# A change to a kernel

A Trainium2 kernel in raw Bass. Each change is traced through the code before it is run; then its result is given, and at the end why.

## The inputs

From the reference program:

~~~python
kernel_name = 'mk_gnn_preln_d4_gnn_r32_cd4fd2'
~~~

The reference program's inputs, by name, type and shape:

~~~text
x: float32 [3125, 64]
src: int32 [53125]
dst: int32 [53125]
edge_attr_64: float32 [53125, 64]
edge_weight: float32 [53125]
L1_gnn_W: float32 [64, 64]
L1_gnn_b: float32 [64]
L2_gnn_W_self: float32 [64, 64]
L2_gnn_W_neigh: float32 [64, 64]
L3_gnn_msg_W1: float32 [192, 128]
L3_gnn_msg_b1: float32 [128]
L3_gnn_msg_W2: float32 [128, 64]
L3_gnn_msg_b2: float32 [64]
L3_gnn_node_W1: float32 [128, 128]
L3_gnn_node_b1: float32 [128]
L3_gnn_node_W2: float32 [128, 64]
L3_gnn_node_b2: float32 [64]
L3_gnn_ln_scale: float32 [64]
L3_gnn_ln_offset: float32 [64]
~~~

## The kernel

This version passes the check below. Parts that the changes do not touch are left out, as marked.

~~~python
from contextlib import ExitStack
import concourse.bass as bass
from concourse import mybir
F32 = mybir.dt.float32
F16 = mybir.dt.float16
BF16 = mybir.dt.bfloat16
I32 = mybir.dt.int32
ALU = mybir.AluOpType
ACT = mybir.ActivationFunctionType
AX = mybir.AxisListType
N = 3125
E = 53125
D = 64
HID = 128
P = 128
NC = -(-N // P)
# ... lines 17 to 21 left out
G = 4
Q = 4
IT = T // (G * Q)
ROUNDS = -(-NC // 4)
# ... lines 26 to 34 left out
PC = NC * PW
PS = 8
# ... lines 37 to 45 left out
TK = T + KC
NOWHERE = 4000
NO_KEY = 512
GW = 42
RP = 3 * GW
SPAN = 4 * P
HIGH = -(-N // SPAN)
# ... lines 53 to 56 left out
SCALE = 1024.0
# ... lines 58 to 64 left out
IT1 = 12
NB = (T - IT1 * Q * G) // (2 * PS)
# ... lines 67 to 70 left out
SUMS1 = Q * IT1 + PS * NB
# ... lines 72 to 90 left out
GP = 125
PASS_DEG, PASS_L0, PASS_L1, PASS_L2, PASS_L3 = 0, 1, 4, 5, 6
NPASS = 7
def general_path(nc, sem, base_row, x, src, dst, edge_attr, edge_weight, w1, b1, w2s, w2n, mw1, mb1, mw2, mb2,
                 nw1, nb1, nw2, nb2, ln_scale, ln_offset, out):
    with ExitStack() as ctx:
        def sb(name, shape, dt=F32):
            return ctx.enter_context(nc.sbuf_tensor(name, shape, dt))
# ... lines 99 to 106 left out
        drel = sb("general_drel", [P, 4 * P])
        src_i = sb("general_src_i", [P, 4 * P], I32)
        wcol = sb("general_wcol", [P, 4 * P])
        ident = sb("general_ident", [P, P])
# ... lines 111 to 123 left out
        mb1_sb = sb("general_mb1_sb", [HID, 1])
        mw2_sb = sb("general_mw2_sb", [HID, D])
# ... lines 126 to 130 left out
        b1_bc = sb("general_b1_bc", [P, D])
# ... lines 132 to 142 left out
        deg = sb("general_deg", [GP, NC, 2])
# ... lines 144 to 160 left out
        hid_t = sb("general_hid_t", [HID, 2, G * P])
        msg = sb("general_msg", [P, 2, G, D])
        big = ctx.enter_context(nc.psum_tensor("general_big", [P, 4, 512], F32))
        seg = ctx.enter_context(nc.psum_tensor("general_seg", [P, 4, 512], F32))
        big_nodes = big[:, :, :].rearrange("p a b -> p (a b)")[0:GP, 0:NC * D].rearrange("p (c d) -> p c d", d=D)
        ld_edges, ld_x, ld_w = sem("ld_edges"), sem("ld_x"), sem("ld_w")
        fills = sem("fills")
        pads = sem("pads")
# ... lines 169 to 172 left out
        seg_done = [sem(f"seg_done{q}") for q in range(Q)]
# ... lines 174 to 180 left out
        hid_ready = [sem(f"hid_ready{r}") for r in range(2)]
        msg_done = [sem(f"msg_done{r}") for r in range(2)]
        msg_ready = [sem(f"msg_ready{r}") for r in range(2)]
        acc_step = sem("acc_step")
        dve_chain = sem("dve_chain")
        pool_chain = sem("pool_chain")
        acc_cleared = sem("acc_cleared")
# ... lines 188 to 191 left out
        ev = sem
# ... lines 193 to 353 left out
        def on_tensor(pe):
# ... lines 355 to 442 left out
            with pe.Fori(0, IT) as it:
                for s in range(Q + 3):
# ... lines 445 to 476 left out
                    if s >= 3:
# ... lines 478 to 485 left out
                        op.then_inc(seg_done[q], 1)
            pe.wait_ge(acc_step, Q * G + NPASS * T)
# ... lines 488 to 502 left out
        def on_vector(dve):
            dve.sem_inc(acc_step, Q * G)
# ... lines 505 to 531 left out
            def edge_pass(n, weighted=False, acc=acc_t, rows=D, l3=False):
                with dve.Fori(0, IT) as it:
                    for q in range(Q):
                        base = it * (Q * G) + q * G
                        dve.wait_ge(seg_done[q], 1 + n * IT + it)
# ... lines 537 to 547 left out
                    for q in range(Q):
# ... lines 549 to 553 left out
                        dve.wait_ge(seg_done[q], 1 + n * IT + it + 1)
                        for j in range(G):
                            dve.wait_ge(acc_step, Q * G + n * T + base + j)
                            window = acc[:, bass.ds(nodes[j], W)]
                            dve.tensor_tensor(window, window, seg[0:rows, bank, j * W:(j + 1) * W], ALU.add).then_inc(acc_step, 1)
            dve.wait_ge(ld_edges, 9 * 16)
            dve.tensor_copy(src_t[:, :, :], raw_src[:, :, :]).then_inc(ev("src_t_ready"), 1)
            dve.tensor_tensor(drel_t[:, :, :], raw_dst[:, :, :], raw_dst[:, :, 0:1].broadcast_to([P, 4, P]), ALU.subtract).then_inc(ev("drel_t_ready"), 1)
            dve.wait_ge(ev("cols_ps"), 3)
            dve.tensor_copy(drel[:, :], big[:, 0, :]).then_inc(ev("edge_cols"), 1)
# ... lines 564 to 567 left out
            dve.tensor_copy(w2s_t[:, :], big[0:D, 3, 0:D]).then_inc(ev("w2_t"), 1)
            dve.tensor_copy(w2n_t[:, :], big[0:D, 3, D:2 * D]).then_inc(ev("w2_t"), 1)
            dve.wait_ge(ev("w2_t"), 2)
            dve.wait_ge(ld_x, 16)
            dve.wait_ge(fills, 7)
# ... lines 573 to 575 left out
            dve.wait_ge(ev("deg_ps"), 1)
# ... lines 577 to 610 left out
            dve.wait_ge(ev("sum_ps3"), 1)
            dve.wait_ge(table_stored, 16 * 4)
            dve.tensor_tensor(cur[:, :, :], cur[:, :, :], big_nodes, ALU.add).then_inc(ev("conv1_in"), 1)
            for k in range(ROUNDS):
                chunks = min(4, NC - 4 * k)
                dve.wait_ge(ev("conv1_ps"), k + 1)
                dve.tensor_copy(h_t[:, 4 * k:4 * k + chunks, :],
                                seg[0:D, k % 4, 0:chunks * GP].rearrange("d (c p) -> d c p", p=GP)).then_inc(ev("conv1_t"), 1)
# ... lines 619 to 626 left out
            dve.sem_inc(ev("h_L2"), 1)
# ... lines 628 to 632 left out
            dve.wait_ge(ev("neigh_out"), 1)
# ... lines 634 to 650 left out
def dense_path(nc, sem, base_row, pair_row, x, src, dst, edge_attr, edge_weight, w1, b1, w2s, w2n, mw1, mb1, mw2, mb2,
               nw1, nb1, nw2, nb2, ln_scale, ln_offset, out):
    with ExitStack() as ctx:
        def sb(name, shape, dt=F32):
            return ctx.enter_context(nc.sbuf_tensor(name, shape, dt))
# ... lines 656 to 663 left out
        def carve(phase, n):
            at = carved[phase]
            carved[phase] = at + n
            assert at + n <= NC * AW // 2
            return a_words[:, at:at + n]
# ... lines 669 to 680 left out
        drel = sb("drel", [P, TK])
        src_i = sb("src_i", [P, TK], I32)
        wcol = sb("wcol", [P, TK])
        ident = sb("ident", [P, P])
# ... lines 685 to 688 left out
        iota_r = sb("iota_r", [P, PC], F16)
# ... lines 690 to 695 left out
        w2_t = sb("w2_t", [2 * D, D])
        b1_bc = sb("b1_bc", [P, D])
# ... lines 698 to 705 left out
        deg = sb("deg", [P, NC, 4])
# ... lines 707 to 723 left out
        nb = h_nb[:, :, 0:D]
# ... lines 725 to 741 left out
        assert keys_at // 2 + THR <= KEYS and N + GW <= NPAD <= KEYS and RP <= P
# ... lines 743 to 754 left out
        X = carve("l3", Q * G * 2 * D).rearrange("p (q j d) -> p q j d", q=Q, j=G)
        onehot3 = carve("l3", Q * G * GW).rearrange("p (q j w) -> p q j w", q=Q, j=G)
        onehot_t = carve("l3", Q * G * P // 2)[0:RP, :].bitcast(BF16).rearrange("p (q e) -> p q e", q=Q)
# ... lines 758 to 765 stand in the diff
        keys = carve("l3", NM * P // 2).bitcast(F16).rearrange("p (u e) -> p u e", u=NM)
        hot_low = carve("l3", NM * 2 * P).bitcast(F16).rearrange("p (u m e) -> p u m e", u=NM, m=4)
        chunk_of = carve("l3", NM * (HIGH + 1)).rearrange("p (u s) -> p u s", u=NM)[:, :, 0:HIGH]
        picked = carve("l3", HIGH * D).rearrange("p (s f) -> p s f", f=D)
        iota_4 = carve("l3", 4)
        y1_t = carve("l3", 4 * P)
        squares = carve("l3", D)
        mw1_se = carve("l3", HID)
# ... lines 774 to 781 stand in the diff
        nb2_bc = carve("l3", D)
        scale_bc = carve("l3", D)
        offset_bc = carve("l3", D)
# ... lines 785 to 812 left out
        big = ctx.enter_context(nc.psum_tensor("big", [P, 4, 512], F32))
        seg = ctx.enter_context(nc.psum_tensor("seg", [P, 4, 512], F32))
        big_nodes = big[:, :, :].rearrange("p a b -> p (a b)")[:, 0:NC * D].rearrange("p (c d) -> p c d", d=D)
        banks = [big[:, b, :] for b in range(4)] + [seg[:, b, :] for b in range(4)]
        ld_edges, ld_x, ld_w, ld_l3 = sem("dense_ld_edges"), sem("dense_ld_x"), sem("dense_ld_w"), sem("ld_l3")
        fills = sem("dense_fills")
        pads = sem("dense_pads")
# ... lines 820 to 827 left out
        seg_done = [sem(f"seg_done{q}") for q in range(Q)]
# ... lines 829 to 835 left out
        hid_ready = [sem(f"hid_ready{r}") for r in range(2)]
        msg_done = [sem(f"msg_done{r}") for r in range(2)]
        msg_ready = [sem(f"msg_ready{r}") for r in range(2)]
        acc_step = sem("acc_step")
# ... lines 840 to 844 left out
        ev = sem
# ... lines 846 to 863 left out
        def load_rows(eng, raw, flat):
            raw = raw.rearrange("p (c e) -> p c e", e=P)
            eng.dma_start(raw[:, 0:3, :], flat[0:3 * P * P].rearrange("(c p e) -> p c e", p=P, e=P)).then_inc(ld_edges, 16)
            eng.dma_start(raw[0:FULL - 3 * P, 3, :], flat[3 * P * P:FULL * P].rearrange("(p e) -> p e", e=P)).then_inc(ld_edges, 16)
            eng.dma_start(raw[FULL - 3 * P:T - 3 * P, 3, 0:TAIL], flat[FULL * P:E].rearrange("(p e) -> p e", p=1)).then_inc(ld_edges, 16)
# ... lines 869 to 873 left out
        def load_edges(sp):
            sp.wait_ge(pads, 4)
            load_rows(sp, raw_dst, dst)
            load_rows(sp, raw_src, src)
            for c in range(4):
                groups = min(P // G, GROUPS - c * P // G)
                sp.dma_start(group_base[0:groups * G, c:c + 1],
                             bass.AP(dst.tensor, c * P * P, [[G * P, groups], [0, G], [1, 1]]),
                             allow_slow_non_contiguous=True).then_inc(ld_edges, 16)
            sp.dma_start(xs[:, 0:NC - 1, :], x[0:(NC - 1) * P, :].rearrange("(c p) d -> p c d", p=P)).then_inc(ld_x, 16)
            sp.wait_ge(ev("x_padded"), 1)
            sp.dma_start(xs[0:LASTN, NC - 1, :], x[(NC - 1) * P:N, :]).then_inc(ld_x, 16)
            for a, b in ((w1_sb[0:D, :], w1), (w1_sb[D:2 * D, :], w1), (w2_cat[:, 0:D], w2n), (w2_cat[:, D:2 * D], w2s),
                         (b1_bc[:, :], b1.partition_broadcast(P))):
                sp.dma_start(a, b).then_inc(ld_w, 16)
        def early_done(eng):
            eng.wait_ge(ld_edges, 13 * 16)
            eng.wait_ge(bases_loaded, 8 * 16)
            eng.wait_ge(ld_x, 32)
            eng.wait_ge(ld_w, 16 * 5)
            eng.wait_ge(fills, FILLS)
        def load_bases(act):
            act.wait_ge(pads, 4)
# ... lines 897 to 906 left out
            act.wait_ge(fills, FILLS - 1)
            nc.scalar.copy(st_d[:, 0:1], ones[:, :]).then_inc(fills, 1)
        def on_sync(sp):
            for many, rows, flat in ((1, drel_16, drel_flat), (2, low_16, low_flat)):
                sp.wait_ge(ev("rows_16_ready"), many)
# ... lines 912 to 920 left out
            sp.wait_ge(ev("spilled"), 16)
            for k in range(ROUNDS):
# ... lines 923 to 929 stand in the diff
            sp.dma_start(mw1_r, mw1[D:2 * D, :]).then_inc(ev("mw1_r_loaded"), 16)
            for a, b in ((mw1_se[0:D, :], mw1[0:D, :]), (mw1_se[D:2 * D, :], mw1[2 * D:3 * D, :]),
                         (mb1_sb, mb1.rearrange("(p a) -> p a", a=1)), (mw2_sb, mw2),
                         (nw1_ah[0:D, :], nw1[D:2 * D, :]), (nw1_ah[D:2 * D, :], nw1[0:D, :]),
# ... lines 934 to 940 stand in the diff
            def load_keys(m, tile, u):
                sp.wait_ge(senders_ready, m + 1)
                sp.dma_start(keys[:, u, :], low_flat[bass.ds(tile * P, P)].partition_broadcast(P)).then_inc(keys_loaded[u], 16)
# ... lines 944 to 947 left out
            def edge_loads(it, q, base, edges):
                sp.wait_ge(hid_done[q % 2], 1 + 2 * it + q // 2)
                if edges == G * P:
                    sp.dma_start(X[:, q, :, D:2 * D],
                                 edge_attr[bass.ds(base * P, G * P), :].rearrange("(j e) d -> e j d", e=P)).then_inc(edges_loaded[q], 16)
# ... lines 953 to 959 left out
                sp.dma_start(drel_bc[:, q, :], drel_flat[bass.ds(base * P, G * P)].partition_broadcast(RP)).then_inc(drel_loaded[q], 16)
            def node_loads(q, base):
                node = load_nodes(sp, base_row, base, 1, N - 1)[0]
                sp.dma_start(prw[:, q, :], pr_table[bass.ds(node, GW), :].rearrange("r (k h) -> (r k) h", k=3)).then_inc(prw_loaded[q], 16)
            sp.wait_ge(drel_stored, 64)
            sp.wait_ge(ev("x_cleared"), 1)
# ... lines 966 to 994 left out
        def pad_edges(pool):
            pool.memset(raw_dst[:, 3 * P:4 * P], NOWHERE).then_inc(pads, 1)
            pool.memset(raw_src[:, 3 * P:4 * P], 0).then_inc(pads, 1)
            pool.memset(raw_w[:, 3 * P:4 * P], 0.0).then_inc(pads, 1)
            pool.memset(group_base, 0)
            pool.memset(pair_base, 0)
            pool.memset(next_base, NOWHERE).then_inc(pads, 1)
            pool.memset(xs[:, NC - 1, :], 0.0).then_inc(ev("x_padded"), 1)
            pool.memset(ident[:, :], 0.0).then_inc(ev("ident_cleared"), 1)
            pool.wait_ge(ev("ident_cleared"), 1)
            pool.affine_select(out=ident[:, :], in_=ident[:, :], compare_op=ALU.not_equal, fill=1.0,
                               base=0, pattern=[[-1, P]], channel_multiplier=1).then_inc(fills, 1)
            for tile, pattern, per_partition in (
                    (starts, [[SUB, THR]], 0), (iota_p[:, :], [[1, 1]], 1), (iota_8[:, :, :], [[1, P], [0, 8]], 0),
                    (iota_43[:, :], [[1, 1]], 43), (iota_r[:, :], [[1, PC]], 0), (chunk_start[:, :], [[P, NC]], 0)):
                pool.iota(tile, pattern, base=0, channel_multiplier=per_partition,
                          allow_small_or_imprecise_dtypes=True).then_inc(fills, 1)
            pool.memset(ones[:, :], 1.0).then_inc(fills, 1)
            pool.memset(hot_l[:, 1, :, :], 0.0).then_inc(fills, 1)
        def on_gpsimd(pool):
# ... lines 1015 to 1019 left out
            def gathers(g, row, slot_free):
                pool.wait_ge(table_stored, 32 * (g + 1))
                with pool.Fori(0, (IT1, IT)[g]) as it:
                    for q in range(Q):
                        pool.wait_ge(idx_ready[q], g * IT1 + it + 1)
# ... lines 1025 to 1032 left out
            def rows_summed(it, q):
                pool.wait_ge(seg_done[q], 1 + it)
            def rows_transposed(it, q):
                pool.wait_ge(transposed[q % 2], 1 + 2 * it + q // 2)
            pool.wait_ge(ld_edges, 13 * 16)
# ... lines 1038 to 1061 left out
            def chunk_distance(c):
                firsts = load_nodes(pool, first_row, c * SUBS, SUBS, T)
                pool.wait_ge(hot_d_ready, c)
                for u in range(SUBS):
                    pool.tensor_tensor(rel[:, u * KS:(u + 1) * KS], dst_c[:, bass.ds(firsts[u], KS)],
                                       chunk_start[:, bass.ds(c, 1)].broadcast_to([P, KS]), ALU.subtract).then_inc(ev("rel_ready"), 1)
                pool.wait_ge(hot_d_used, c)
                for u in range(SUBS):
                    pool.tensor_copy(w_near[:, u * KS:(u + 1) * KS, :], w_parts[:, bass.ds(firsts[u], KS), :]).then_inc(ev("w_near_ready"), 1)
            chunk_distance(0)
            with pool.Fori(1, NC) as c:
                chunk_distance(c)
# ... lines 1074 to 1083 stand in the diff
            peeled = NODES_LAG
            def one_step(it, s, first, last):
                for lag, f in stages:
                    if first <= s - lag < last:
                        f(it + (s - lag) // Q, (s - lag) % Q)
            for s in range(peeled * Q):
                one_step(0, s, 0, GROUPS)
            with eng.Fori(peeled, IT) as it:
                for s in range(Q):
                    one_step(it, s, -longest, Q)
            for s in range(longest):
                one_step(IT, s, -longest, 0)
                between(s)
        def nodes_done(it, q, at):
            return q == at and not (isinstance(it, int) and it < NODES_LAG)
        def copy_idx(it, q):
            nc.scalar.copy(idx[:, q, :], src_i[:, bass.ds(it * (Q * G) + q * G, G)]).then_inc(idx_ready[q], 1)
        def on_scalar(act):
            for free in x_t_ready + hid_ready + msg_ready:
                act.sem_inc(free, 1)
            act.sem_inc(window_kept, 4)
            act.wait_ge(ld_edges, 13 * 16)
            nc.scalar.copy(dst_t, raw_dst).then_inc(ev("dst_t_ready"), 1)
            act.wait_ge(ev("drel_t_ready"), 1)
            nc.scalar.copy(drel_16, drel_t).then_inc(ev("rows_16_ready"), 1)
# ... lines 1109 to 1111 left out
            act.wait_ge(ev("src_low_ready"), 1)
            nc.scalar.copy(low_16, src_low).then_inc(ev("rows_16_ready"), 1)
# ... lines 1114 to 1117 left out
            nc.scalar.copy(w2_t[:, :], banks[7][:, 0:D]).then_inc(ev("edge_cols"), 1)
            act.wait_ge(ev("centred0"), 1)
            nc.scalar.activation(cur[:, :, :], total, ACT.Square).then_inc(ev("squares0"), 1)
            act.wait_ge(ev("edges_cleared"), 1)
            def keep_windows(it, degrees):
                bases = load_nodes(act, pair_row, it * PS, PS, N - 1)
                for k in range(PS):
                    act.wait_ge(window_built, it * PS + (PS + 1 + k))
                    act.wait_ge(window_kept, it * PS + (k + 4))
                    nc.scalar.copy(A[:, :, bass.ds(bases[k], PW)],
                                   big[:, k % 4, 0:PC].rearrange("p (s d) -> p s d", d=PW)).then_inc(window_kept, 1)
                    if degrees and k == PS - 2:
                        act.wait_ge(hot_d_used, it)
                        nc.scalar.copy(deg[:, bass.ds(it - 1, 1), :], seg[:, 0:1, 0:4]).then_inc(ev("deg_kept"), 1)
# ... lines 1132 to 1136 left out
            def copy_turned2(k):
                n = min(4, NC - 4 * k) * P
                act.wait_ge(ev("h_ps_L2"), k + 1)
# ... lines 1140 to 1149 stand in the diff
                    act.wait_ge(ev("sums_ps"), n * ROUNDS + k + 1)
                    if n * ROUNDS + k >= 2:
                        act.wait_ge(ev("sums_nodes"), n * ROUNDS + k - 1)
                    nc.scalar.activation(sums_t[:, k % 2, 0:cols], seg[:, 2 + k % 2, 0:cols], ACT.Copy,
                                         scale=1.0 / SCALE).then_inc(ev("sums_t"), 1)
# ... lines 1155 to 1161 left out
            for k in range(ROUNDS):
                n = min(4, NC - 4 * k) * P
                act.wait_ge(ev("conv1_ps"), k + 1)
                nc.scalar.copy(acc_t[:, 4 * k * P:4 * k * P + n], seg[0:D, k % 2, 0:n]).then_inc(ev("conv1_t"), 1)
            def next_idx1(it, q):
                act.wait_ge(seg_done[q], 1 + it)
# ... lines 1168 to 1183 left out
            for q in range(Q):
                act.wait_ge(seg_done[q], 1 + IT1)
# ... lines 1186 to 1190 left out
            def copy_h(k):
                n = min(4, NC - 4 * k) * P
                act.wait_ge(ev("h_ps_L3"), k + 1)
                nc.scalar.copy(acc_mem[:, 4 * k * P:4 * k * P + n], seg[:, k % 4, 0:n]).then_inc(ev("h_t_L3"), 1)
# ... lines 1195 to 1205 left out
                copy_h(k)
            pr_high(3)
            for k in range(ROUNDS):
# ... lines 1209 to 1216 stand in the diff
                act.wait_ge(transposed[q % 2], 1 + 2 * it + q // 2)
                copy_idx(it, q)
            def copy_rows(it, q):
                r, k = q % 2, it * 2 + q // 2
                act.wait_ge(transposed[r], k + 3)
                act.wait_ge(hid_done[r], k + 2)
                nc.scalar.copy(x_t[:, r, :], big[:, r, :]).then_inc(x_t_ready[r], 1)
# ... lines 1224 to 1237 stand in the diff
            for free in seg_done + hid_done + msg_done:
                pe.sem_inc(free, 1)
            for free in hid_done:
# ... lines 1241 to 1245 left out
            pe.wait_ge(fills, FILLS)
            def turn_rows0(b, t, name):
                pe.wait_ge(ev(name + "_ready"), 1)
                for c in range(4):
                    op = nc.tensor.transpose(banks[b][:, c * P:(c + 1) * P], t[:, c * P:(c + 1) * P], ident[:, :])
# ... lines 1251 to 1264 left out
            pe.wait_ge(ld_w, 16 * 5)
            pe.wait_ge(ev("ranges_ready"), 1)
            nc.tensor.transpose(banks[7][:, 0:D], w2_cat[:, :], ident[0:D, 0:D]).then_inc(ev("w2_ps"), 1)
# ... lines 1268 to 1300 left out
            def turn2(k):
# ... lines 1302 to 1306 left out
                op.then_inc(ev("h_ps_L2"), 1)
# ... lines 1308 to 1313 left out
            def dense_sums(n):
# ... lines 1315 to 1318 left out
                def turn_round(k):
                    pe.wait_ge(ev("sums_t"), n * ROUNDS + k + 1)
                    if n == 3 and k >= 4:
                        pe.wait_ge(ev("rows2_read"), k - 3)
# ... lines 1323 to 1382 left out
            def apply_block(b, buf, q, early):
                if q == 0:
                    pe.wait_ge(window_kept, (b + ITB) * PS + (PS + 4))
                    pe.wait_ge(acc_step, sums_added((b + 1) * Q))
# ... lines 1387 to 1394 left out
            def group_sums(g):
# ... lines 1396 to 1398 left out
                if g >= 2:
                    pe.wait_ge(acc_step, sums_added(sum_step(g - 2) + ADD_LAG) + 1)
                for j in range(G):
                    side = j % 2 * D
                    op = nc.tensor.matmul(seg[side:side + D, q % 2, 0:GW], row1(q, j), onehot1[q][:, j, :],
                                          start=(j < 2), stop=(j >= G - 2))
                op.then_inc(seg_done[q], 1)
# ... lines 1406 to 1412 left out
            for q in range(Q):
                apply_block(NB - 1, (NB - 1) % 2, q, False)
                if q == 1:
                    pe.wait_ge(acc_step, Q + SUMS1 - PS)
                    conv1_late(0, (9, 10, SIDE + 9, SIDE + 10, 11))
            pe.wait_ge(acc_step, Q + SUMS1)
            conv1_late(1, range(SIDE + 11, NC))
            dense_sums(3)
            for k in range(ROUNDS - 2, ROUNDS):
# ... lines 1422 to 1428 stand in the diff
                for k in ks:
                    if k >= 4:
                        pe.wait_ge(ev("h_t_L3"), k - 3)
                    for c in range(4 * k, min(4 * k + 4, NC)):
                        op = nc.tensor.transpose(seg[:, k % 4, (c % 4) * P:(c % 4 + 1) * P], h_nb[:, c, :], ident[:, :])
                    op.then_inc(ev("h_ps_L3"), 1)
                for k in ks:
# ... lines 1436 to 1438 left out
                    else:
                        pe.wait_ge(ev("rows2_read"), min(k + 4, ROUNDS - 1))
                    for c in range(4 * k, min(4 * k + 4, NC)):
# ... lines 1442 to 1448 stand in the diff
                u = MADE.index(q)
                pe.wait_ge(senders_ready, it * NM + (u + NM + 1))
# ... lines 1451 to 1461 left out
            def node_hidden(it, q):
# ... lines 1463 to 1465 left out
                pe.wait_ge(acc_step, it * Q + (Q + SUMS1 - 2 * Q))
                pe.wait_ge(ev("node_weights_ready"), 1)
                nc.tensor.matmul(made[:, 0:P], nw1_ah, acc_mem[:, bass.ds(it * P - NODES_LAG * P, P)],
                                 start=True, stop=True).then_inc(ev("y1_ps"), 1)
            def turn_rows(it, q):
                r, k = q % 2, it * 2 + q // 2
                if q in MADE:
                    pe.wait_ge(gathered[q], it * (16 * G - 16) + (16 * G * IT1 + 16 * G - 16))
                    pe.wait_ge(rows_chosen, it * NM + (MADE.index(q) + 2))
                else:
                    pe.wait_ge(gathered[q], (it + (IT1 + 1)) * (16 * G))
                pe.wait_ge(edges_loaded[q], (it + 1) * 16)
                pe.wait_ge(x_t_ready[r], k + 1)
                for j in range(G):
                    op = nc.tensor.transpose(big[:, r, j * P:(j + 1) * P], X[:, q, j, :], ident[:, :])
                op.then_inc(transposed[r], 1)
            def hidden_sums(it, q):
                r, k = q % 2, it * 2 + q // 2
                pe.wait_ge(x_t_ready[r], k + 2)
                pe.wait_ge(hid_ready[r], k + 1)
                pe.wait_ge(onehot_t_ready[q], it + 1)
                pe.wait_ge(prw_loaded[q], (it + 1) * 16)
# ... lines 1488 to 1512 stand in the diff
            pe.wait_ge(ev("y1_ready"), last.start + 1)
            for c in range(4):
                op = nc.tensor.matmul(big[:, 0, c * D:(c + 1) * D], y1_t[:, c * P:(c + 1) * P], nw2_sb, start=True, stop=True)
            op.then_inc(ev("y1_used"), 1)
        def on_vector(dve):
            dve.sem_inc(acc_step, Q)
# ... lines 1519 to 1525 left out
            def per_feature(v):
                return v.rearrange("p (a d) -> p a d", a=1).broadcast_to([P, NC, D])
# ... lines 1528 to 1543 left out
            def weighted_hots1(it, q):
                dve.wait_ge(seg_done[q], it + 1)
                for j in range(G):
                    t = it * (Q * G) + (q * G + j)
                    op = dve.tensor_scalar(onehot1[q][:, j, :], iota_r[:, 0:GW], drel[:, bass.ds(t, 1)], wcol[:, bass.ds(t, 1)],
# ... lines 1549 to 1557 stand in the diff
                dve.wait_ge(seg_done[q], it + (2 + n * IT1))
                dve.wait_ge(acc_step, steps_done)
                window = (acc_mem, acc_t)[n][:, bass.ds(node, GW)]
                dve.tensor_tensor(window, window, sums, ALU.add).then_inc(acc_step, 1)
            def weighted_lanes(b, h):
                it = b + ITB
                tiles = bass.ds(b * (2 * PS) + (T1 + 8 * h), 8)
# ... lines 1565 to 1567 left out
                for m, part in enumerate((mantissa_hi, mantissa_lo)):
                    op = dve.tensor_tensor(hot_l1[:, h, m, :, :], lanes1,
                                           part[:, tiles].rearrange("p (a k) -> p a k", a=1).broadcast_to([P, P, 8]), ALU.mult)
                op.then_inc(lanes_ready, 1)
            def weighted_hots(b, q):
                it = b + ITB
                for k in (2 * q, 2 * q + 1):
                    dve.wait_ge(window_built, it * PS + (k + 5))
                    for j, (low, high) in enumerate(SUBWIN):
                        t = b * (2 * PS) + (T1 + 2 * k + j)
                        wide = NC * (high - low)
                        op = dve.tensor_scalar(hot_r1[:, 2 * (k % 4) + j, 0:wide], iota_r[:, 0:wide], key_r[:, bass.ds(t, 1)],
                                               scale1[:, bass.ds(t, 1)], ALU.is_equal, ALU.mult)
                    op.then_inc(hot_r_ready, 1)
            def add_pairs(b, buf, half, steps_done):
                nodes = load_nodes(dve, pair_row, b * PS + (T1 // 2 + 4 * half), 4, N - 1)
                dve.wait_ge(ev("applied"), b + 1)
                for i in range(4):
                    k = 4 * half + i
                    dve.wait_ge(acc_step, steps_done + i)
                    window = acc_mem[:, bass.ds(nodes[i], PW)]
                    dve.tensor_tensor(window, window, seg[:, 2 + buf, k * PW:(k + 1) * PW], ALU.add).then_inc(acc_step, 1)
            def early_nodes(b, buf):
# ... lines 1591 to 1599 left out
                bias = b1_bc.rearrange("p (a d) -> p a d", a=1).broadcast_to([P, 2, D])
# ... lines 1601 to 1625 left out
            def senders(it, q):
# ... lines 1627 to 1639 left out
            def node_step(it, j, op):
                op.then_inc(ev("node_steps"), 1)
                dve.wait_ge(ev("node_steps"), it * NODE_STEPS + (j - NODES_LAG * NODE_STEPS))
            def node_norm(it, q):
# ... lines 1644 to 1646 left out
                node_step(it, 3, dve.tensor_reduce(st_c[:, bass.ds(it - NODES_LAG, 1)], squares, AX.X, ALU.add))
                node_step(it, 4, dve.tensor_tensor(node_of(nb, it), node_of(nb, it), one_node(scale_bc), ALU.mult))
                node_step(it, 5, dve.tensor_tensor(node_of(xs, it), node_of(xs, it), node_of(hs, it), ALU.add))
                node_step(it, 6, dve.tensor_tensor(node_of(xs, it), node_of(xs, it), one_node(offset_bc), ALU.add))
            def choose_rows(it, q):
# ... lines 1652 to 1656 left out
                dve.tensor_scalar(chunk_of[:, u, :], iota_r[:, 0:HIGH], src_high[:, bass.ds(t, 1)], None, ALU.is_equal).then_inc(ev("chunk_found"), 1)
                dve.wait_ge(ev("chunk_found"), m + 1)
                dve.wait_ge(rows_made, m + (NM + 1))
                dve.tensor_tensor(picked, made.rearrange("p (s f) -> p s f", f=D),
                                  chunk_of[:, u, :].rearrange("p (s a) -> p s a", a=1).broadcast_to([P, HIGH, D]), ALU.mult).then_inc(ev("picked"), 1)
                dve.wait_ge(ev("picked"), m + 1)
                dve.wait_ge(transposed[q % 2], 1 + 2 * it + q // 2)
                op = dve.tensor_reduce(X[:, q, 2, 0:D], picked.rearrange("p s f -> p f s"), AX.X, ALU.add)
                if nodes_done(it, q, 1):
                    op = node_step(it, 1, dve.tensor_tensor(node_of(nb, it), node_rows.rearrange("p (a d) -> p a d", a=1), one_node(nb2_bc), ALU.add))
                    dve.sem_inc(rows_chosen, 1)
# ... lines 1668 to 1678 stand in the diff
                dve.tensor_scalar(onehot_t[:, q, :], drel_bc[:, q, :], row_of[0:RP, 0:1], None, ALU.is_equal).then_inc(onehot_t_ready[q], 1)
            dve.wait_ge(ld_edges, 13 * 16)
            dve.wait_ge(bases_loaded, 8 * 16)
            dve.wait_ge(fills, FILLS)
            def rows_of(v):
                return v.rearrange("p (c e) -> p c e", e=P)
            def per_tile(v):
                return v.rearrange("p (c a) -> p c a", a=1).broadcast_to([P, 4, P])
# ... lines 1687 to 1695 left out
            dve.tensor_scalar(src_low, raw_src, SPAN - 1, None, ALU.bitwise_and).then_inc(ev("src_low_ready"), 1)
# ... lines 1697 to 1700 left out
            dve.wait_ge(ld_x, 32)
# ... lines 1702 to 1716 left out
            def window_hots(it, degrees):
                for h in range(2):
                    dve.wait_ge(window_built, it * PS + (5 + 4 * h))
                    same_as(hot_l[:, h, :, :], key_l[:, bass.ds(it * (2 * PS) + 8 * h, 8)], P, 8)
                    same_as(hot_b[:, h, :, :], key_b[:, bass.ds(it * PS + 4 * h, 4)], NC, 4).then_inc(lanes_ready, 1)
# ... lines 1722 to 1734 left out
            dve.wait_ge(ev("squares0"), 1)
# ... lines 1736 to 1877 left out
            def third_norm(k):
                cols = slice(4 * k, min(4 * k + 4, NC))
                dve.wait_ge(ev("turn2_used"), k + 1)
                dve.tensor_tensor(xs[:, cols, :], xs[:, cols, :], round_rows(k)[:, 0:cols.stop - cols.start, :], ALU.add).then_inc(ev("rows2_read"), 1)
                dve.wait_ge(ev("rows2_read"), k + 1)
# ... lines 1883 to 1906 left out
            dve.sem_inc(ev("h_parts_ready"), 1)
            link(dve.tensor_scalar(src_high.bitcast(I32), src_i[:, 0:T], 9, None, ALU.logical_shift_right))
            link(dve.tensor_copy(src_high, src_high.bitcast(I32)))
            for k in range(ROUNDS + 1):
# ... lines 1911 to 1914 left out
                if k:
                    cols = slice(4 * k - 4, min(4 * k, NC))
                    dve.wait_ge(ev("pr_middle"), k)
# ... lines 1918 to 1924 stand in the diff
                invsqrt(st_b[:, cols], st_a[:, cols], st_d[:, cols])
            def scaled_out(part):
                cols = OUTS[part]
                link(dve.tensor_tensor(nb[:, cols, :], nb[:, cols, :], per_node(st_b)[:, cols, :], ALU.mult))
                dve.tensor_tensor(xs[:, cols, :], xs[:, cols, :], nb[:, cols, :], ALU.add).then_inc(ev("out_ready"), 1)
            def last_nodes(v):
                return v.rearrange("p (a d) -> p a d", a=1).broadcast_to([P, 4, D])
# ... lines 1932 to 1938 left out
            for weights, many in ((nw2_sb, HID), (nb2_bc, P)):
                link(dve.tensor_reduce(st_a[0:many, 0:1], weights, AX.X, ALU.add))
# ... lines 1941 to 1948 stand in the diff
            cols = OUTS[1]
            dve.wait_ge(ev("y1_used"), 1)
            link(dve.tensor_tensor(nb[:, cols, :], big[:, 0, 0:4 * D].rearrange("p (c d) -> p c d", d=D), last_nodes(nb2_bc), ALU.add))
            link(dve.tensor_tensor(cur[:, cols, :], nb[:, cols, :], nb[:, cols, :], ALU.mult))
            link(dve.tensor_reduce(st_c[:, cols], cur[:, cols, :], AX.X, ALU.add))
            link(dve.tensor_tensor(nb[:, cols, :], nb[:, cols, :], last_nodes(scale_bc), ALU.mult))
            last_norm(1)
            scaled_out(1)
# ... lines 1957 to 1964 stand in the diff
        sems = {}
        def sem(name):
# ... lines 1967 to 2030 left out
        def _(dve):
# ... lines 2032 to 2047 left out
            dve.tensor_scalar(same[:, 0, T - 1:T], base_row[:, T1 - G:T1 - G + 1], PW - 0.5 - (SIDE * P - GW), None, ALU.add).then_inc(base_steps, 1)
            dve.wait_ge(base_steps, 12)
            dve.tensor_scalar(same[:, 0, :], same[:, 0, :], PW - 0.5, None, ALU.is_gt).then_inc(base_steps, 1)
            dve.tensor_scalar(same[:, 3, :], same[:, 3, :], GW - 0.5, None, ALU.is_gt).then_inc(base_steps, 1)
# ... lines 2052 to 2081 left out
~~~

## The check

Each version is built for the chip and then run in the instruction-level simulator with its race detector on. The run must end, and the outputs must be finite and agree with the reference within bounds. A version can fail by a data race, a semaphore race, a deadlock, NaN or inf, wrong values, a read of memory that it has not written, or a refusal by the build. The simulator fills memory that was never written with NaN and refuses most reads of bytes that still belong to an earlier tile.

## Change 1, to the kernel above

~~~diff
--- before.py
+++ after.py
@@ -758,8 +758,9 @@
         drel_bc = carve("l3", Q * G * P // 2)[0:RP, :].bitcast(F16).rearrange("p (q e) -> p q e", q=Q)
         prw = carve("l3", Q * HID // 2)[0:RP, :].bitcast(BF16).rearrange("p (q h) -> p q h", q=Q)
         x_t = carve("l3", 2 * G * P).rearrange("p (r e) -> p r e", r=2)
-        hid_t = carve("l3", 2 * G * P).rearrange("p (r e) -> p r e", r=2)
-        msg = carve("l3", Q * G * D).rearrange("p (q j d) -> p q j d", q=Q, j=G)
+        hid_t = carve("l3", Q * G * P).rearrange("p (q e) -> p q e", q=Q)
+        msg_t = carve("l3", G * P)
+        msg = carve("l3", Q * G * D).rearrange("p (h j r d) -> p h j r d", h=Q // 2, j=G, r=2)
         pr_parts = carve("l3", NC * 3 * HID // 2).bitcast(BF16).rearrange("p (c k h) -> p c k h", k=3, h=HID)
         pr_rest = carve("l3", NC * HID).rearrange("p (c h) -> p c h", h=HID)
         h_parts = carve("l3", NC * D).bitcast(F16).rearrange("p (k c f) -> p k c f", k=2, f=D)
@@ -774,8 +775,7 @@
         mw1_r = carve("l3", HID)[D:2 * D, :]
         mb1_sb = carve("l3", 1)
         mw2_sb = carve("l3", D)
-        mb2_bc = carve("l3", G * D)
-        mb2_below = carve("l3", G * D)
+        mb2_sb = carve("l3", 1)
         nw1_ah = carve("l3", HID)
         nb1_sb = carve("l3", 1)
         nw2_sb = carve("l3", D)
@@ -923,7 +923,6 @@
                 cols = slice(4 * k * P, min(4 * (k + 1) * P, WIDE))
                 sp.dma_start(A[:, SS:NC, cols], spill[:, :, cols]).then_inc(ev(f"reloaded{k}"), 16)
             sp.wait_ge(ev("parts_ready"), len(PIECES) + 2 * ROUNDS + 3)
-            sp.dma_start(b1_bc[:, :], mb2.partition_broadcast(P)).then_inc(ev("ld_b2"), 16)
             sp.wait_ge(table_ready, 3)
             sp.dma_start(table_nodes[:, HALVES[0], :], hs[:, HALVES[0], :]).then_inc(table_stored, 16)
             sp.wait_ge(ev("adjacency_over"), 1)
@@ -934,7 +933,7 @@
                          (nb1_sb, nb1.rearrange("(p a) -> p a", a=1)), (nw2_sb, nw2),
                          (nb2_bc, nb2.partition_broadcast(P)),
                          (scale_bc, ln_scale.partition_broadcast(P)), (offset_bc, ln_offset.partition_broadcast(P)),
-                         *((mb2_bc[:, j * D:(j + 1) * D], mb2.partition_broadcast(P)) for j in range(G))):
+                         *((mb2_sb[r * D:(r + 1) * D, :], mb2.rearrange("(p a) -> p a", a=1)) for r in range(2))):
                 sp.dma_start(a, b).then_inc(ld_l3, 16)
             sp.wait_ge(table_ready, 4)
             sp.dma_start(table_nodes[:, HALVES[1], :], hs[:, HALVES[1], :]).then_inc(table_stored, 16)
@@ -1074,10 +1073,17 @@
             pool.wait_ge(ev("sums_nodes"), 3 * ROUNDS)
             pool.memset(acc_mem[D:2 * D, 0:NPAD], 0.0).then_inc(ev("lower_cleared"), 1)
             gathers(0, row1, rows_summed)
+            def clear_sums(k):
+                pool.wait_ge(ev("h_ps_L2"), k + 1)
+                pool.memset(nb[:, 4 * k:min(4 * k + 4, NC), :], 0.0).then_inc(ev("sums_cleared"), 1)
+            for k in range(4):
+                clear_sums(k)
             pool.wait_ge(ev("adjacency_over"), 1)
             pool.memset(X[:, Q - 1, :, :], 0.0).then_inc(ev("x_cleared"), 1)
             pool.iota(iota_4, [[P, 4]], base=0, channel_multiplier=1, allow_small_or_imprecise_dtypes=True).then_inc(ev("chooser_ready"), 1)
             pool.wait_ge(ev("x_cleared"), 1)
+            for k in range(4, ROUNDS):
+                clear_sums(k)
             gathers(1, lambda q, j: X[:, q, j, 0:D], rows_transposed)
         def steps(eng, stages, between=lambda s: None):
             longest = max(lag for lag, _ in stages)
@@ -1140,10 +1146,6 @@
                 if k >= 2:
                     act.wait_ge(ev("turn2_used"), k - 1)
                 nc.scalar.copy(turn2_ring[:, k % 2, 0:n], seg[:, k % 2, 0:n]).then_inc(ev("h_t_L2"), 1)
-                act.wait_ge(ev("ld_b2"), 16)
-                for c in range(4 * k, min(4 * k + 4, NC)):
-                    op = nc.scalar.activation(nb[:, c, :], b1_bc[:, :], ACT.Copy, scale=deg[:, c, 0:1])
-                op.then_inc(ev("mb2_counted"), 1)
             def copy_sums(n):
                 for k in range(ROUNDS):
                     cols = min(4 * P, WIDE - 4 * k * P)
@@ -1209,8 +1211,7 @@
                 pr_middle(k)
                 if k + 4 < ROUNDS:
                     pr_high(k + 4)
-            act.wait_ge(ld_l3, 15 * 16)
-            nc.scalar.activation(mb2_below, mb2_bc, ACT.Copy, scale=-1.0).then_inc(ev("mb2_ready"), 1)
+            act.wait_ge(ld_l3, 13 * 16)
             def next_idx(it, q):
                 if isinstance(it, int) and it == 0:
                     return
@@ -1224,14 +1225,21 @@
             def hidden(it, q):
                 r, k = q % 2, it * 2 + q // 2
                 act.wait_ge(hid_done[r], k + 3)
-                act.wait_ge(msg_done[r], k + 1)
-                nc.scalar.activation(hid_t[:, r, :], big[:, 2 + r, :], ACT.Relu, bias=mb1_sb).then_inc(hid_ready[r], 1)
+                act.wait_ge(msg_done[0], k)
+                nc.scalar.activation(hid_t[:, q, :], big[:, 2 + r, :], ACT.Relu, bias=mb1_sb).then_inc(hid_ready[r], 1)
+            def message_relu(it, q):
+                if q % 2 == 0:
+                    return
+                k = it * 2 + q // 2
+                act.wait_ge(msg_done[0], k + 2)
+                act.wait_ge(msg_done[1], k + 1)
+                nc.scalar.activation(msg_t, seg[:, 2, :], ACT.Relu, bias=mb2_sb).then_inc(msg_ready[0], 1)
             def node_relu(it, q):
                 if not nodes_done(it, q, 0):
                     return
                 act.wait_ge(ev("y1_ps"), it + (1 - NODES_LAG))
                 nc.scalar.activation(y1_t[:, 0:P], made[:, 0:P], ACT.Relu, bias=nb1_sb).then_inc(ev("y1_ready"), 1)
-            steps(act, [(0, next_idx), (2, node_relu), (3, copy_rows), (4, hidden)])
+            steps(act, [(0, next_idx), (2, node_relu), (3, copy_rows), (4, hidden), (5, message_relu)])
             act.wait_ge(ev("y1_ps"), OUTS[1].start + 1)
             nc.scalar.activation(y1_t[:, :], seg[:, 0, 0:4 * P], ACT.Relu, bias=nb1_sb).then_inc(ev("y1_ready"), 1)
         def on_tensor(pe):
@@ -1422,7 +1430,7 @@
                 turn2(k)
             for k in range(ROUNDS - 2, ROUNDS):
                 weigh2(k)
-            pe.wait_ge(ev("mb2_counted"), ROUNDS)
+            pe.wait_ge(ev("sums_cleared"), ROUNDS)
             pe.wait_ge(ev("mw1_r_loaded"), 16)
             for half, ks in enumerate((range(0, 3), range(3, ROUNDS))):
                 pe.wait_ge(ev("h_L3"), half + 1)
@@ -1442,7 +1450,7 @@
                         op = nc.tensor.matmul(big[:, k % 4, (c % 4) * HID:(c % 4 + 1) * HID], h_t[:, c * P:(c + 1) * P], mw1_r, start=True, stop=True)
                     op.then_inc(ev("pr_ps"), 1)
             pe.wait_ge(ev("pr_copied"), ROUNDS)
-            pe.wait_ge(ld_l3, 15 * 16)
+            pe.wait_ge(ld_l3, 13 * 16)
             def make_rows(it, q):
                 if q not in MADE:
                     return
@@ -1488,25 +1496,40 @@
                 nc.tensor.matmul(big[:, 2 + r, :], mw1_se, x_t[:, r, :], start=True, stop=False)
                 nc.tensor.matmul(big[:, 2 + r, :], prw[:, q, :], onehot_t[:, q, :], start=False, stop=True).then_inc(hid_done[r], 1)
             def message_sums(it, q):
-                r, k = q % 2, it * 2 + q // 2
-                pe.wait_ge(hid_ready[r], k + 2)
-                pe.wait_ge(msg_ready[r], k + 1)
+                if q % 2 == 0:
+                    return
+                k = it * 2 + q // 2
+                pe.wait_ge(hid_ready[0], k + 2)
+                pe.wait_ge(hid_ready[1], k + 2)
+                pe.wait_ge(msg_ready[0], k + 1)
+                for r in range(2):
+                    op = nc.tensor.matmul(seg[r * D:(r + 1) * D, 2, :], mw2_sb, hid_t[:, q - 1 + r, :], start=True, stop=True)
+                op.then_inc(msg_done[0], 1)
+            def turn_messages(it, q):
+                if q % 2 == 0:
+                    return
+                k = it * 2 + q // 2
+                pe.wait_ge(msg_ready[0], k + 2)
+                pe.wait_ge(msg_ready[1], k + 1)
                 for j in range(G):
-                    op = nc.tensor.matmul(seg[:, 2 + r, j * D:(j + 1) * D], hid_t[:, r, j * P:(j + 1) * P],
-                                          mw2_sb, start=True, stop=True)
-                op.then_inc(msg_done[r], 1)
+                    op = nc.tensor.transpose(seg[:, 3, j * P:(j + 1) * P], msg_t[:, j * P:(j + 1) * P], ident[:, :])
+                op.then_inc(msg_done[1], 1)
             def window_sums(it, q):
-                r, k = q % 2, it * 2 + q // 2
-                pe.wait_ge(msg_ready[r], k + 2)
+                if q % 2 == 0:
+                    return
+                k, h = it * 2 + q // 2, q // 2
+                pe.wait_ge(msg_ready[1], k + 2)
                 pe.wait_ge(onehot_ready[q], it + (IT1 + 1))
                 pe.wait_ge(acc_step, it * Q + (Q + SUMS1 + q - 1))
                 for j in range(G):
-                    op = nc.tensor.matmul(seg[r * D:(r + 1) * D, 0, 0:GW], msg[:, q, j, :], onehot3[:, q, j, :],
-                                          start=(j == 0), stop=(j == G - 1))
-                op.then_inc(seg_done[q], 1)
+                    for r in range(2):
+                        op = nc.tensor.matmul(seg[r * D:(r + 1) * D, 0, h * GW:(h + 1) * GW], msg[:, h, j, r, :], onehot3[:, q - 1 + r, j, :],
+                                              start=(j == 0), stop=(j == G - 1))
+                        if j == G - 1:
+                            op.then_inc(seg_done[q - 1 + r], 1)
             pe.wait_ge(ev("h_parts_ready"), 1)
             pe.wait_ge(ev("chooser_ready"), 1)
-            steps(pe, [(0, make_rows), (1, turn_rows), (0, node_hidden), (2, hidden_sums), (3, message_sums), (5, window_sums)])
+            steps(pe, [(0, make_rows), (1, turn_rows), (0, node_hidden), (6, window_sums), (2, hidden_sums), (4, turn_messages), (3, message_sums)])
             pe.wait_ge(acc_step, Q + SUMS1 + GROUPS)
             last = OUTS[1]
             nc.tensor.matmul(seg[:, 0, 0:4 * P], nw1_ah, acc_mem[:, last.start * P:last.stop * P], start=True, stop=True).then_inc(ev("y1_ps"), 1)
@@ -1549,9 +1572,13 @@
                                            ALU.is_equal, ALU.mult)
                 op.then_inc(onehot_ready[q], 1)
             def plain_hots(it, q):
-                dve.wait_ge(seg_done[q], it + (1 + IT1))
-                dve.tensor_tensor(onehot3[:, q, :, :], iota_r[:, 0:GW].rearrange("p (a w) -> p a w", a=1).broadcast_to([P, G, GW]),
-                                  drel[:, bass.ds(it * (Q * G) + q * G, G)].rearrange("p (j a) -> p j a", a=1).broadcast_to([P, G, GW]),
+                if q % 2 == 0:
+                    return
+                for r in range(2):
+                    dve.wait_ge(seg_done[q - 1 + r], it + (1 + IT1))
+                dve.tensor_tensor(onehot3[:, q - 1:q + 1, :, :].rearrange("p q j w -> p (q j) w"),
+                                  iota_r[:, 0:GW].rearrange("p (a w) -> p a w", a=1).broadcast_to([P, 2 * G, GW]),
+                                  drel[:, bass.ds(it * (Q * G) + (q - 1) * G, 2 * G)].rearrange("p (j a) -> p j a", a=1).broadcast_to([P, 2 * G, GW]),
                                   ALU.is_equal).then_inc(onehot_ready[q], 1)
             def add_window(n, sums, it, q, steps_done):
                 node = load_nodes(dve, base_row, it * (Q * G) + q * G, 1, N - 1)[0]
@@ -1668,11 +1695,19 @@
                 else:
                     op.then_inc(rows_chosen, 1)
             def message(it, q):
-                r, k = q % 2, it * 2 + q // 2
-                dve.wait_ge(msg_done[r], k + 2)
+                if q % 2 == 0:
+                    return
+                k, h = it * 2 + q // 2, q // 2
+                dve.wait_ge(msg_done[1], k + 2)
+                dve.wait_ge(seg_done[q - 1], it + (1 + IT1))
                 dve.wait_ge(seg_done[q], it + (1 + IT1))
-                dve.tensor_tensor(msg[:, q, :, :], seg[:, 2 + r, 0:G * D].rearrange("p (j d) -> p j d", d=D),
-                                  mb2_below.rearrange("p (j d) -> p j d", d=D), ALU.max).then_inc(msg_ready[r], 1)
+                dve.tensor_copy(msg[:, h, :, :, :].rearrange("p j r d -> p (j r d)"), seg[:, 3, :]).then_inc(msg_ready[1], 1)
+            def add_windows(it, q):
+                if q % 2 == 0:
+                    return
+                h = q // 2
+                for r in range(2):
+                    add_window(1, seg[r * D:(r + 1) * D, 0, h * GW:(h + 1) * GW], it, q - 1 + r, it * Q + (Q + SUMS1 + q - 1 + r))
             def receivers(it, q):
                 dve.wait_ge(hid_done[q % 2], 1 + 2 * it + q // 2)
                 dve.wait_ge(drel_loaded[q], (it + 1) * 16)
@@ -1918,7 +1953,7 @@
                     link(dve.tensor_tensor(pr_parts[:, cols, 2, :], pr_rest[:, cols, :], pr_parts[:, cols, 1, :], ALU.subtract))
             dve.sem_inc(ev("pr_ready"), 1)
             dve.wait_ge(ev("chooser_ready"), 1)
-            dve.wait_ge(ev("mb2_ready"), 1)
+            dve.wait_ge(ld_l3, 13 * 16)
             def last_norm(part):
                 cols = OUTS[part]
                 link(dve.tensor_scalar(st_a[:, cols], st_c[:, cols], 1.0 / D, EPS, ALU.mult, ALU.add))
@@ -1941,8 +1976,8 @@
                 link(dve.tensor_scalar(st_c[0:many, 0:1], st_a[0:many, 0:1], 1.0 / D, None, ALU.mult))
                 link(dve.tensor_scalar(weights, weights, st_c[0:many, 0:1], None, ALU.subtract))
             dve.sem_inc(ev("node_weights_ready"), 1)
-            steps(dve, [(1, receivers), (4, message), (0, senders), (2, plain_hots), (0, node_norm),
-                        (7, lambda it, q: add_window(1, seg[q % 2 * D:(q % 2 + 1) * D, 0, 0:GW], it, q, it * Q + (Q + SUMS1 + q))),
+            steps(dve, [(1, receivers), (5, message), (0, senders), (4, plain_hots), (0, node_norm),
+                        (7, add_windows),
                         (0, choose_rows)],
                   between)
             scaled_out(0)
@@ -1957,8 +1992,8 @@
         return {'chunk_start': chunk_start, 'tile_widths': tile_widths, 'load_edges': load_edges, 'load_bases': load_bases, 'pad_edges': pad_edges, 'early_done': early_done, 'sync': on_sync, 'gpsimd': on_gpsimd, 'scalar': on_scalar, 'tensor': on_tensor, 'vector': on_vector}
 SHARED = {"sum_ps2": "early_steps", "ow_ready0": "pr_high", "ow_ready1": "pr_middle", "ow_ready2": "keys_loaded0", "ow_ready3": "keys_loaded1",
           "rstd_in": "senders_ready", "rstd_out": "rows_made", "self_out": "rows_chosen", "self_kept": "chunk_found",
-          "neigh_out": "h_parts_ready", "acc_cleared": "rows2_read", "deg_ps": "chooser_ready", "pads": "mb2_counted",
-          "w2_t": "mb2_ready", "sum_ps0": "node_weights_ready", "sum_ps1": "node_steps", "ld_w": "picked", "fills": "rows_16_ready", "h_L2": "src_low_ready", "ld_x": "x_cleared", "ld_edges": "ld_b2", "sum_ps3": "squares0"}
+          "neigh_out": "h_parts_ready", "acc_cleared": "rows2_read", "deg_ps": "chooser_ready", "pads": "sums_cleared",
+          "sum_ps0": "node_weights_ready", "sum_ps1": "node_steps", "ld_w": "picked", "fills": "rows_16_ready", "h_L2": "src_low_ready", "ld_x": "x_cleared", "sum_ps3": "squares0"}
 def build(nc, *args):
     dst = args[2]
     with ExitStack() as ctx:
~~~

### Trace

1. The diff in order.
   - Carves: `hid_t` goes from 1024 to 2048 words, `msg_t` (512) is new, `msg` stays 1024 but is laid out (h j r d). `mb2_bc` and `mb2_below` (256 each) go and `mb2_sb` (1) comes.
   - SP: the `ld_b2` load into `b1_bc` goes; two `mb2_sb` loads replace four.
   - Pool: `clear_sums` zeroes `nb` in seven pieces and increments `sums_cleared`.
   - ACT: the `nb` seed and `mb2_below` go; `hidden` writes by q; `message_relu` is new.
   - PE: new `message_sums` (seg bank 2), `turn_messages` (bank 3), `window_sums` (bank 0); lags change.
   - DVE: `plain_hots`, `message` and `add_windows` work by pair.
   - Waits: `ld_l3` 15*16 becomes 13*16, and DVE's `mb2_ready` becomes an `ld_l3` wait. `SHARED` drops two entries and renames one.

2. Arithmetic. Previously the message was max(m, -mb2), and `nb` was seeded with degree times mb2. Now it is relu(m + mb2) with a zero seed. These sums are equal, since max(m, -b) + b = relu(m + b) for each edge. Padded edges have an all-zero one-hot row (`NOWHERE`), so their relu adds nothing.

3. Layout. `message_sums` puts group q-1+r on partitions r*64..r*64+63, with columns (j e). `msg_t` keeps that. The transpose of block j gives rows e and columns (r d) at bank 3 offset j*128, so the bank reads (j r d). `msg[:, h]` is (j r d), 4*2*64 = 512, matching. `window_sums` then pairs `msg[:, h, j, r, :]` with `onehot3[:, q - 1 + r, j, :]`, the right group.

4. Operand legality. The `message_sums` matmul outputs are 64 x 512 fp32, one bank, starting at partition 0 or 64. Transposes are fp32 with fp32 `ident`. `mb2_sb` is [128,1], written on both halves. `tensor_copy` and `add_window` each have one PSUM input.

5. Is 13*16 the right count? The list has mw1_se 2, mb1 1, mw2 1, nw1_ah 2, nb1 1, nw2 1, nb2 1, scale 1, offset 1 = 11. Before it was 11 + 4 = 15; now 11 + 2 = 13. The count holds for all three waiters.

6. Space: net +1024 + 512 - 512 + 1 = 1025 words, 4100 bytes, against `NC * AW // 2`. AW and some carves are left out, so the total cannot be formed. The printed carves come to some 20 thousand words.

7. Could `clear_sums(k)` overwrite `nb` too early, or run into another access? The removed ACT seed wrote the same columns after `h_ps_L2` k+1 too, but it also sat behind `ld_b2`, `turn2_used` and ACT's own order. The body of `turn2` is left out. `h_ps_L2` is attached to its last transpose, and PE matmuls complete in order, so if it reads `h_nb` those reads are over. Later DVE work in `third_norm` depends on `turn2_used`, reached through `h_t_L2`, which ACT raised before the old seed. The old seed was therefore unordered with it as well, so `third_norm` cannot be relying on `nb`. The reader is covered by `pe.wait_ge(ev("sums_cleared"), ROUNDS)`: 7 memsets, 7 increments, only the full total waited for.

8. Can Pool block there? `clear_sums(0..3)` precedes the wait for `adjacency_over`. What raises `adjacency_over` is left out, but PE's `turn2` calls need nothing printed from Pool after `gathers(0)`. SP loads `mw1_r` after `adjacency_over` and PE waits for it straight after `sums_cleared`, so no printed line closes a cycle.

9. Names. General `pads` now shares with `sums_cleared`; the dense path uses `dense_pads`. `ld_b2` and `mb2_ready` have no remaining printed use. DVE's lost wait on `mb2_ready` covered the constants' loads, which `ld_l3` now covers directly.

10. Semaphore values for pair k = 2*it + q//2; `hid_ready`, `msg_ready` and `msg_done` start at 1.
    - k=0: `hidden` for q=0 and q=1 waits `msg_done[0]` >= 0 and each `hid_ready` becomes 2. `message_sums` needs 2, 2 and `msg_ready[0]` >= 1; `msg_done[0]` becomes 2. `message_relu` needs 2 and `msg_done[1]` >= 1; `msg_ready[0]` becomes 2. `turn_messages` needs 2 and `msg_ready[1]` >= 1; `msg_done[1]` becomes 2. `message` needs 2; `msg_ready[1]` becomes 2, and `window_sums` asks for 2.
    - Middle k=10: `hidden` asks `msg_done[0]` >= 10, which is pair 8, the previous user of those two `hid_t` slots. `message_sums` asks `msg_ready[0]` >= 11, pair 9's read of bank 2. `message_relu` asks `msg_done[1]` >= 11, pair 9's read of `msg_t`. `turn_messages` asks `msg_ready[1]` >= 11, pair 9's read of bank 3.
    - The last pair follows the same formulas, and the drain in `steps` uses the new longest lags (5 on ACT, 6 on PE).

11. `msg[:, h]` and `onehot3` reuse: both writers wait `seg_done` of both groups for it + 1 + IT1, the previous iteration's windows. `onehot_ready` is raised only for odd q, and only odd q is waited for in the third layer.

12. Does bank 0 collide, with both halves h in one bank? `window_sums` at q=3 waits `acc_step` >= it*Q + Q + SUMS1 + 2, so both q=0 and q=1 adds are over; at q=1 it waits for all earlier iterations. DVE may start adding r=0 while the last r=1 matmul writes partitions 64-127. The Trainium skill's PSUM page reports different quadrants of one bank running clean, and these halves are different quadrants. A `start` for r=1 clears bits in its own quadrants only, and a `start` for the other h meets finished columns.

13. Does the new lag order deadlock? PE step T runs `turn_messages` on index T-4, needing `message_relu` at ACT step T+1. That ACT step needs index T-2 transposed (PE T-1), T-3 hidden (PE T-1), `message_sums` T-4 (PE T-1) and `turn_messages` T-6 (PE T-2). All are earlier. `window_sums` at T has index T-6: `message` is at DVE T-1, `plain_hots` at T-2, the previous add at T-1. DVE T-1 needs `turn_messages` of T-6 at PE T-2 and windows of T-8 at PE T-2. No cycle appears.

14. Node work: `node_hidden` needs groups through 4*it-9, added at DVE step 4*it-2, as with the previous lag 7. The final matmul into bank 0 waits for all of `acc_step`.

15. Weighing: no fault stands. The riskiest new access is Pool's memset of `nb`, closed by the `h_ps_L2` wait and PE's `sums_cleared` wait, with the body of `turn2` unseen. The carve total is the other residue. The forecast is a pass.

Verdict before the run: it passes the check (chance of passing: 82 in 100).

### Result

The version passed the check. It also gave the right result on a Trainium2 chip.

## Why change 1 passed

A near version failed with a data race:

~~~text
PsumBankConflict: PSUM bank conflict (core 0): PE WRITE(seg) and the earlier DVE READ(seg) both use PSUM bank 4, partitions 0-31, and nothing orders them: the earlier instruction is DVE instruction #1760 and engine PE is only synchronized with DVE instructions through #1759.
Prior Instruction I-11104 : DVE TensorTensor out=[dt.float32@acc_mem_set:R[DVE_tmp_11107][[3896, 64], [1, 42]]] in=[dt.float32@acc_mem_set:R[DVE_tmp_11107][[3896, 64], [1, 42]], dt.float32@seg_set:[[2048, 64], [1, 42]]] op=AluOpType.add  update:S[acc_step]++1
[cut]
~~~

From that version to this one:

~~~diff
--- before.py
+++ after.py
@@ -1521,5 +1521,5 @@
                 pe.wait_ge(msg_ready[1], k + 2)
                 pe.wait_ge(onehot_ready[q], it + (IT1 + 1))
-                pe.wait_ge(acc_step, it * Q + (Q + SUMS1 + q - 3))
+                pe.wait_ge(acc_step, it * Q + (Q + SUMS1 + q - 1))
                 for j in range(G):
                     for r in range(2):
~~~

It holds because both pair halves `h` share bank 0 of `seg`, and `window_sums` waits until DVE has read the earlier pair there. `acc_step` stands at Q + SUMS1 before the third layer, and each `add_window` raises it by one. The wait `it * Q + (Q + SUMS1 + q - 1)` at q=3 asks for two adds of the current iteration, groups 0 and 1. At q=1 it asks for every add of earlier iterations.

With `q - 3`, the near version asks at q=3 only for the adds of earlier iterations. PE may then write columns `h * GW` of bank 0 while DVE still reads the other half. The message shows this. The DVE add reads `seg` from its start, 64 partitions by 42 columns, which is h=0 and r=0. PE is synchronized only through #1759, and the read is #1760. Bank 4 is `seg`'s first bank if `big` holds the first four. The PE instruction is not named; it is likely a q=3 matmul.

The columns are disjoint, but the Trainium skill's PSUM page makes bank and quadrant the unit of collision. For the same reason the r=0 add may overlap the last r=1 matmul, because they lie on partitions 0-63 and 64-127.

The trace in hindsight. The forecast was right. Step 12 decided it: two adds of the current iteration at q=3, all earlier iterations at q=1, and separate quadrants for r=0 and r=1. Step 15 ranked Pool's memset of `nb` as riskiest, but the near version broke at the wait that step 12 had closed. Step 6 could not form the carve total, step 7 did not see the body of `turn2` and inferred from the order of the old seed that `third_norm` does not rely on `nb`, and step 8 did not see what raises `adjacency_over`. The pass settles these doubts for the build and the simulated run, and the right result on the chip agrees.

To carry over. When a change packs two in-flight results into one PSUM bank, count the wait before the next matmul against the reads of the other result, by bank and quadrant, even though their columns are disjoint.
